# Two transformer layers: causal attention and gated FFN with quantised weights

A Trainium2 kernel in raw Bass, and a series of changes to it. Each change is traced through the code, then its result is given.

The kernel runs two layers over 1,024 tokens of 256 channels, each with a layer norm, causal attention with 16 heads, a second layer norm and a SiLU-gated feed-forward block. Outside attention, the tensor engine passes its results through two rings of four PSUM banks, whose jobs are numbered by `A_AT` and `B_AT`; the scalar engine drains ring A and the vector engine ring B, counted by `a_full`, `a_free`, `b_full` and `b_free`. Attention follows the static list `ORDER`: scores for the row maximum, a transpose (`turn`) of that maximum, exponentiated scores, and the product with `v1`. The sync queue stacks bf16 parts of q and k into `qS` and `kS` by way of DRAM, and the pool engine computes `rstd` and prepares the FFN weights. All five engines run their own streams, ordered only by explicit semaphore counts.

## The inputs

The reference program's inputs, by name, type and shape:

~~~text
L0_attn_x: float32 [1, 1024, 256]
L0_attn_Wq: float32 [256, 256]
L0_attn_bq: float32 [256]
L0_attn_Wk: float32 [256, 256]
L0_attn_bk: float32 [256]
L0_attn_Wv: float32 [256, 256]
L0_attn_bv: float32 [256]
L0_attn_Wo: float32 [256, 256]
L0_attn_bo: float32 [256]
L0_ffn_wq_gate: int32 [704, 256]
L0_ffn_s_gate: float32 [704]
L0_ffn_wq_up: int32 [704, 256]
L0_ffn_s_up: float32 [704]
L0_ffn_wq_down: int32 [256, 704]
L0_ffn_s_down: float32 [256]
L1_attn_Wq: float32 [256, 256]
L1_attn_Wk: float32 [256, 256]
L1_attn_Wv: float32 [256, 256]
L1_attn_Wo: float32 [256, 256]
L1_ffn_gate_w: float32 [256, 768]
L1_ffn_up_w: float32 [256, 768]
L1_ffn_down_w: float32 [768, 256]
L1_ffn_gate_scale: float32 [768]
L1_ffn_up_scale: float32 [768]
L1_ffn_down_scale: float32 [256]
~~~

## The kernel

This version passes the check below.

~~~python
from contextlib import ExitStack
import numpy as np
import concourse.bass as bass
from concourse import mybir
P = 128
T, C = 1024, 256
NH, HD = 16, 16
HID0, HID1 = 704, 768
NT = T // P
CH = 512
NC = T // CH
CJ = C // P
G = 4
NG = NH // G
TPC = CH // P
LAYERS = 2
HT = 6
NEG = -3.0e38
EPS = 1e-5
ZERO_POINT = 128.0
SCALE = float(HD) ** -0.5
F32, BF16, FP16, I32 = mybir.dt.float32, mybir.dt.bfloat16, mybir.dt.float16, mybir.dt.int32
ALU = mybir.AluOpType
ACT = mybir.ActivationFunctionType
AX_X = mybir.AxisListType.X
Q_PARTS = (0, 0, 0, 1, 1, 2)
K_PARTS = (0, 1, 2, 0, 1, 0)
QK_ROWS = len(Q_PARTS) * HD
ALIBI_ROWS = (3, 0)
MAX_ROWS = 2
K_MAX = [QK_ROWS + a for a in ALIBI_ROWS]
K_EXP = [k + MAX_ROWS for k in K_MAX]
def hid_rows(layer, ht):
    return min(P, (HID0, HID1)[layer] - ht * P)
def ring_a_jobs():
    jobs = []
    for L in range(LAYERS):
        jobs += [("xnT", L, t) for t in range(NT)]
        if L == 0:
            jobs += [("w1T", m) for m in range(4)]
            jobs += [(w, k) for w in ("gateT", "upT", "downT") for k in range(HT // 2)]
        jobs += [("onT", L, t) for t in range(NT)]
        if L == 0:
            jobs += [("ffnT", L, t) for t in range(NT)]
        jobs += [("gate", L, c, ht) for c in range(NC) for ht in range(HT)]
    return jobs
def ring_b_jobs():
    jobs = []
    for L in range(LAYERS):
        jobs += [("qk", L, mt, w, c) for mt in range(CJ) for w in range(2) for c in range(NC)]
        jobs += [("v", L, t) for t in range(NT)]
        for t in range(NT + 2):
            if t < NT:
                jobs.append(("on", L, t))
            if t >= 2:
                jobs.append(("wo", L, t - 2))
        if L == 1:
            jobs += [("ffnT", L, t) for t in range(NT)]
        jobs += [("up", L, c, ht) for c in range(NC) for ht in range(HT)]
        jobs += [("down", L, t) for t in range(NT)]
    return jobs
A_AT = {job: n for n, job in enumerate(ring_a_jobs())}
B_AT = {job: n for n, job in enumerate(ring_b_jobs())}
def max_items(c):
    items = []
    if c > 0:
        items += [(qt, 0, (h,), 0, CH * c) for qt in range(TPC) for h in range(G)]
    for qt in reversed(range(TPC)):
        keys = P * (qt + 1)
        per = CH // keys
        items += [(qt, 1, tuple(range(h, h + per)), CH * c, keys) for h in range(0, G, per)]
    return items
T_LAG = 3
LEAD = 22
RATIO = 3.6
def attention_order():
    entries = []
    waiting = []
    for cg in range(NC * NG):
        for n, it in enumerate(max_items(cg // NG)):
            entries.append(("max", cg, it))
            if waiting and n == T_LAG:
                entries.append(("turn", waiting.pop()))
        waiting.append(cg)
    entries.append(("turn", waiting.pop()))
    order, done = [], 0
    def upto(n):
        nonlocal done
        while done < min(n, len(entries)):
            order.append(entries[done])
            done += 1
    steps = exp_steps()
    turned = {e[1]: n + 1 for n, e in enumerate(entries) if e[0] == "turn"}
    for s, (cg, kt) in enumerate(steps):
        upto(max(int(LEAD + RATIO * s), turned[cg] + (3 if kt == 0 else 0)))
        order.append(("exp", s))
        if s >= 1:
            order.append(("pv", s - 1))
    upto(len(entries))
    order.append(("pv", len(steps) - 1))
    return order
def exp_steps():
    return [(cg, kt) for cg in range(NC * NG) for kt in range(TPC * (cg // NG + 1))]
STEPS = exp_steps()
ORDER = attention_order()
N_MAX = sum(e[0] in ("max", "turn") for e in ORDER)
LAST_STEP = {cg: max(s for s, x in enumerate(STEPS) if x[0] == cg) for cg in range(NC * NG)}
def step_span(s):
    cg, kt = STEPS[s]
    c, g = cg // NG, cg % NG
    return g, c, kt, max(kt * P - c * CH, 0), kt * P >= c * CH
def alibi_tail():
    bf16 = mybir.dt.np(BF16)
    start = 2.0 ** -0.5
    slopes = np.array([start * start ** i for i in range(NH)], np.float32)
    bias = slopes[:, None] * (np.arange(T, dtype=np.float32) - np.float32(T - 1))[None, :]
    rest = bias.astype(np.float32) / np.float32(SCALE)
    rows = []
    for _ in range(3):
        part = rest.astype(bf16)
        rows.append(part)
        rest = rest - part.astype(np.float32)
    rows += [np.ones((NH, T), bf16)] * MAX_ROWS
    return np.stack(rows)
def two_layer_kernel(nc, a, out, tail):
    with ExitStack() as ctx:
        def sb(name, shape, dt):
            return ctx.enter_context(nc.sbuf_tensor(name, shape, dt))
        def sem(name):
            return ctx.enter_context(nc.semaphore(name))
        ps = ctx.enter_context(nc.psum_tensor("ps", [P, 8, CH], F32))
        x = sb("x", [P, NT, C], F32)
        xn = sb("xn", [P, NT, C], F32)
        xnT = sb("xnT", [P, CJ, T], F32)
        xhl = xnT[:, :, :].bitcast(FP16).rearrange("p j (s t) -> p j s t", s=2)
        parts = sb("parts", [P, 4, 3, CH], BF16)
        rest = sb("rest", [P, 2, CH], F32)
        qS = sb("qS", [P, NH, T], BF16)
        kS = sb("kS", [P, NH, T], BF16)
        v1 = sb("v1", [P, NT, NH, 2 * HD], F32)
        prob = sb("prob", [P, 3, G, CH], F32)
        oT = sb("oT", [P, NG, T], F32)
        onT = sb("onT", [P, 2, CJ, P], F32)
        rec = sb("rec", [P, 2, NH], F32)
        mx = sb("mx", [P, 2, TPC, G, 2], F32)
        mm = sb("mm", [P, 2, TPC * G], F32)
        mneg = sb("mneg", [P, 2, 2, G, TPC], BF16)
        mT = sb("mT", [2 * G * TPC, 2, P], BF16)
        w0 = sb("w0", [P, 4, CJ, C], F32)
        w1r = oT[:, :, :].rearrange("p g t -> p (g t)")[:, 0:4 * CJ * C].rearrange(
            "p (m j i) -> p m j i", m=4, j=CJ)
        w1T = sb("w1T", [P, 4, CJ, C], F32)
        bqk = sb("bqk", [P, 2, CJ], F32)
        bv = sb("bv", [P, C], F32)
        bo = sb("bo", [P, C], F32)
        flat = prob[:, :, :, :].rearrange("p r g q -> p (r g q)")
        g0 = flat[:, 0:2 * HT * C].rearrange("p (m k i) -> p m k i", m=2, k=HT)
        d0 = flat[:, 2 * HT * C:2 * HT * C + CJ * HID0].rearrange("p (j i) -> p j i", j=CJ)
        s0 = sb("s0", [P, 2, HT], F32)
        sd0 = sb("sd0", [P, CJ], F32)
        gu0T = sb("gu0T", [P, 2, CJ, HID0], F32)
        d0T = sb("d0T", [P, HT, C], F32)
        w8 = gu0T[:, :, :, :].rearrange("p m j i -> p (m j i)")[:, 0:CJ * HID1]
        w8m = d0T[:, :, :].rearrange("p k i -> p (k i)")
        gu1 = sb("gu1", [P, 2, CJ, HID1], FP16)
        d1 = w0[:, :, :, :].rearrange("p m j i -> p (m j i)")[:, 0:HT * C].rearrange("p (k i) -> p k i", k=HT)
        s1 = sb("s1", [P, 2, HT], F32)
        sd1 = sb("sd1", [P, C], F32)
        stats = sb("stats", [P, NT, 6], F32)
        mv = sb("mv", [P, NT, 2], F32)
        ve = sb("ve", [P, NT], F32)
        rstd = sb("rstd", [P, NT], F32)
        nhalf = sb("nhalf", [P, NT], F32)
        ident = sb("ident", [P, P], F32)
        identb = sb("identb", [P, P], BF16)
        mask_q = sb("mask_q", [P, P], BF16)
        mask_k = sb("mask_k", [P, P], BF16)
        fT = qS[:, :, :].rearrange("p h t -> p (h t)").bitcast(F32)[:, 0:HT * T].rearrange(
            "p (k t) -> p k t", k=HT)
        sg = rest
        qk_dram = [nc.dram_tensor(f"qk_scratch{L}", [2, 3, C, T], BF16, kind="Internal").ap() for L in range(LAYERS)]
        m_dram = nc.dram_tensor("m_scratch", [LAYERS, NC * NG, 2 * G * TPC, P], BF16, kind="Internal").ap()
        x_in = [sem(f"x_in{h}") for h in range(2)]
        w0_in = sem("w0_in")
        b0_in = sem("b0_in")
        w1_in = sem("w1_in")
        ffn0_in = sem("ffn0_in")
        ffn1s_in = sem("ffn1s_in")
        w8_in = sem("w8_in")
        tail_in = sem("tail_in")
        a_full, a_free = sem("a_full"), sem("a_free")
        b_full, b_free = sem("b_full"), sem("b_free")
        s_full, s_free = sem("s_full"), sem("s_free")
        m_full, m_free = sem("m_full"), sem("m_free")
        pv_done, o_taken = sem("pv_done"), sem("o_taken")
        consts, consts_step = sem("consts"), sem("consts_step")
        stats_done, rstd_done, xn_done = sem("stats_done"), sem("rstd_done"), sem("xn_done")
        rstd_step = sem("rstd_step")
        dve_step = sem("dve_step")
        hi_done, mid_done, lo_done = sem("hi_done"), sem("mid_done"), sem("lo_done")
        saved = [sem(f"saved{k}") for k in range(4)]
        stacked = [sem(f"stacked{mt}") for mt in range(CJ)]
        mneg_done, mT_done, m_saved, m_stacked = sem("mneg_done"), sem("mT_done"), sem("m_saved"), sem("m_stacked")
        ones_k = sem("ones_k")
        ffn0_w, ffn0_d = sem("ffn0_w"), sem("ffn0_d")
        w8_exp, w8_round, w8_step = sem("w8_exp"), sem("w8_round"), sem("w8_step")
        x_biased = sem("x_biased")
        silu_done, f_done = sem("silu_done"), sem("f_done")
        fx_hi = sem("fx_hi")
        x_final = sem("x_final")
        stored = sem("stored")
        ctx.enter_context(nc.allow_non_contiguous_dma(reason="biases and scales, a few elements per partition"))
        block = ctx.enter_context(nc.Block())
        N_QK = CJ * 2 * NC
        N_STEP = len(STEPS)
        def attn_w(L, m):
            return w0[:, m] if L == 0 else w1T[:, m]
        @block.sync
        def _(sp):
            xin = a["L0_attn_x"].rearrange("o (t p) c -> p (o t) c", p=P)
            for h in range(2):
                sp.dma_start(x[:, 4 * h:4 * h + 4, :], xin[:, 4 * h:4 * h + 4, :]).then_inc(x_in[h], 16)
            sp.dma_start(kS[QK_ROWS:K_EXP[0], :, :], tail).then_inc(tail_in, 16)
            for m, n in enumerate(("Wq", "Wk", "Wv", "Wo")):
                sp.dma_start(w1r[:, m], a[f"L1_attn_{n}"].rearrange("(j p) i -> p j i", p=P)).then_inc(w1_in, 16)
            full = HID0 // P
            for m, n in enumerate(("gate", "up")):
                w = a[f"L0_ffn_wq_{n}"]
                sp.dma_start(g0[:, m, 0:full].bitcast(I32), w[0:full * P].rearrange("(k p) i -> p k i", p=P)).then_inc(ffn0_in, 16)
                sp.dma_start(g0[0:HID0 - full * P, m, full].bitcast(I32), w[full * P:HID0]).then_inc(ffn0_in, 16)
            sp.dma_start(d0[:, :, :].bitcast(I32), a["L0_ffn_wq_down"].rearrange("(j p) i -> p j i", p=P)).then_inc(ffn0_in, 16)
            for L in range(LAYERS):
                for mt in range(CJ):
                    for n in range(4):
                        job = L * N_QK + mt * 4 + n
                        w, c = n // NC, n % NC
                        sp.wait_ge(lo_done, job + 1)
                        dst = qk_dram[L][w, :, mt * P:(mt + 1) * P, c * CH:(c + 1) * CH].rearrange("s p t -> p s t")
                        sp.dma_start(dst, parts[:, n]).then_inc(saved[n], 16)
                    for n in range(4):
                        sp.wait_ge(saved[n], 16 * (L * CJ + mt + 1))
                    heads = NH // CJ
                    for w, (stack, order) in enumerate(((qS, Q_PARTS), (kS, K_PARTS))):
                        for r, part in enumerate(order):
                            src = qk_dram[L][w, part, mt * P:(mt + 1) * P, :].rearrange("(h d) t -> d h t", d=HD)
                            sp.dma_start(stack[r * HD:(r + 1) * HD, mt * heads:(mt + 1) * heads, :], src).then_inc(stacked[mt], 16)
                for cg in range(NC * NG):
                    c, g = cg // NG, cg % NG
                    n = L * NC * NG + cg
                    sp.wait_ge(mT_done, n + 1)
                    sp.dma_start(m_dram[L, cg], mT[:, cg % 2, :]).then_inc(m_saved, 16)
                    sp.wait_ge(m_saved, 16 * (n + 1))
                    dst = qS[K_MAX[L]:K_EXP[L], g * G:(g + 1) * G, c * CH:(c + 1) * CH]
                    src = m_dram[L, cg].rearrange("(s h t) q -> s h (t q)", s=2, h=G)
                    if n:
                        sp.wait_ge(m_stacked, 16 * n)
                    sp.dma_start(dst, src).then_inc(m_stacked, 16)
            yout = out.rearrange("o (t p) c -> p (o t) c", p=P)
            for t in range(NT):
                sp.wait_ge(x_final, t + 1)
                sp.dma_start(yout[:, t, :], x[:, t, :]).then_inc(stored, 16)
            sp.wait_ge(stored, 16 * NT)
        @block.gpsimd
        def _(pool):
            k = [0]
            def chain(ins):
                ins.then_inc(consts_step, 1)
                k[0] += 1
                pool.wait_ge(consts_step, k[0])
            nc.gpsimd.memset(nhalf[:], -0.5)
            nc.gpsimd.memset(ident[:], 0.0)
            nc.gpsimd.memset(identb[:], 0.0)
            nc.gpsimd.memset(mask_q[:], 0.0)
            chain(nc.gpsimd.memset(mask_k[:], 0.0))
            for m in (ident, identb):
                nc.gpsimd.affine_select(out=m[:], in_=m[:], compare_op=ALU.not_equal, fill=1.0, base=0,
                                        pattern=[[-1, P]], channel_multiplier=1)
            nc.gpsimd.affine_select(out=mask_q[:], in_=mask_q[:], compare_op=ALU.is_ge, fill=NEG, base=0,
                                    pattern=[[-1, P]], channel_multiplier=1)
            nc.gpsimd.affine_select(out=mask_k[:], in_=mask_k[:], compare_op=ALU.is_ge, fill=NEG, base=0,
                                    pattern=[[1, P]], channel_multiplier=-1).then_inc(consts, 1)
            def rstd_of(n):
                half = slice(4 * (n % 2), 4 * (n % 2) + 4)
                pool.wait_ge(stats_done, n + 1)
                nc.gpsimd.tensor_scalar(ve[:, half], mv[:, half, 1], EPS, None, ALU.add).then_inc(rstd_step, 1)
                pool.wait_ge(rstd_step, n + 1)
                nc.gpsimd.tensor_tensor(rstd[:, half], ve[:, half], nhalf[:, half], ALU.pow).then_inc(rstd_done, 1)
            rstd_of(0)
            rstd_of(1)
            pool.wait_ge(rstd_done, 2)
            chain(nc.gpsimd.memset(qS[QK_ROWS:QK_ROWS + ALIBI_ROWS[0], :, :], 1.0))
            nc.gpsimd.memset(v1[:, :, :, HD:2 * HD], 1.0).then_inc(consts, 1)
            pool.wait_ge(ffn0_in, 16 * 10)
            for m in range(2):
                for ht in range(HT):
                    r = hid_rows(0, ht)
                    w = g0[0:r, m, ht]
                    if m * HT + ht and (r < P or ht == 0):
                        pool.wait_ge(ffn0_w, m * HT + ht)
                    nc.gpsimd.tensor_scalar(w, w.bitcast(I32), -ZERO_POINT, s0[0:r, m, ht:ht + 1], ALU.add, ALU.mult).then_inc(ffn0_w, 1)
            pool.wait_ge(ffn0_w, 2 * HT)
            for j in range(CJ):
                nc.gpsimd.tensor_scalar(d0[:, j], d0[:, j].bitcast(I32), -ZERO_POINT, sd0[:, j:j + 1], ALU.add, ALU.mult).then_inc(ffn0_w, 1)
            pool.wait_ge(xn_done, NT)
            pool.wait_ge(b0_in, 16 * 4)
            for t in range(NT):
                nc.gpsimd.tensor_tensor(x[:, t], x[:, t], bo[:], ALU.add).then_inc(x_biased, 1)
            rstd_of(2)
            rstd_of(3)
            pool.wait_ge(b_full, B_AT["on", 0, 0] + 1)
            pool.wait_ge(rstd_done, 4)
            nc.gpsimd.memset(kS[K_MAX[1]:K_EXP[1], :, :], 1.0).then_inc(ones_k, 1)
            pool.wait_ge(ones_k, 1)
            rstd_of(4)
            rstd_of(5)
            pool.wait_ge(ffn1s_in, 16 * 3)
            w8_src = [a["L1_ffn_gate_w"].rearrange("(j p) i -> p j i", p=P),
                      a["L1_ffn_up_w"].rearrange("(j p) i -> p j i", p=P),
                      a["L1_ffn_down_w"].rearrange("(k p) i -> p k i", p=P)]
            for n in range(3):
                if n:
                    pool.wait_ge(w8_round, n)
                pool.dma_start(w8.rearrange("p (j i) -> p j i", j=w8_src[n].shape[1]), w8_src[n]).then_inc(w8_in, 16)
                pool.wait_ge(w8_exp, n + 1)
                chain(nc.gpsimd.tensor_scalar(w8m[:], w8m[:], 2.0 ** -6, 1.5 * 2.0 ** 20, ALU.max, ALU.mult))
                chain(nc.gpsimd.tensor_tensor(w8, w8, w8m[:], ALU.add))
                chain(nc.gpsimd.tensor_tensor(w8, w8, w8m[:], ALU.subtract))
                chain(nc.gpsimd.tensor_scalar(w8m[:], w8, 0.55 * 2.0 ** 120, 0.0, ALU.mult, ALU.mult))
                if n < 2:
                    dst = gu1[:, n].rearrange("p j i -> p (j i)")
                    nc.gpsimd.tensor_tensor(dst, w8, w8m[:], ALU.add).then_inc(w8_round, 1)
                else:
                    dst = d1[:, :, :].rearrange("p k i -> p (k i)")
                    chain(nc.gpsimd.tensor_tensor(dst, w8, w8m[:], ALU.add))
                    for ht in range(HT):
                        ins = nc.gpsimd.tensor_tensor(d1[:, ht], d1[:, ht], sd1[:], ALU.mult)
                    ins.then_inc(w8_round, 1)
            rstd_of(6)
            rstd_of(7)
        @block.tensor
        def _(pe):
            def take_a(job):
                n = A_AT[job]
                if n >= 4:
                    pe.wait_ge(a_free, n - 3)
                return ps[:, n % 4]
            def take_b(job):
                n = B_AT[job]
                if n >= 4:
                    pe.wait_ge(b_free, n - 3)
                return ps[:, 4 + n % 4]
            def ln_transposes(job, ln, L, take, full):
                for t in range(NT):
                    bank = take((job, L, t))
                    pe.wait_ge(xn_done, ln * NT + t + 1)
                    for j in range(CJ):
                        mmi = nc.tensor.transpose(bank[:, j * P:(j + 1) * P], xn[:, t, j * P:(j + 1) * P], ident[:])
                    mmi.then_inc(full, 1)
            def weight_transposes():
                pe.wait_ge(w1_in, 16 * 4)
                for m in range(4):
                    bank = take_a(("w1T", m))
                    for jo in range(CJ):
                        for ji in range(CJ):
                            mmi = nc.tensor.transpose(bank[:, ji * C + jo * P:ji * C + (jo + 1) * P],
                                                      w1r[:, m, jo, ji * P:(ji + 1) * P], ident[:])
                    mmi.then_inc(a_full, 1)
                for m, name in enumerate(("gateT", "upT")):
                    for k in range(HT // 2):
                        bank = take_a((name, k))
                        pe.wait_ge(ffn0_w, m * HT + 2 * k + 2)
                        for i in range(2):
                            r = hid_rows(0, 2 * k + i)
                            for j in range(CJ):
                                mmi = nc.tensor.transpose(bank[:, j * C + i * P:j * C + i * P + r],
                                                          g0[0:r, m, 2 * k + i, j * P:(j + 1) * P], ident[0:r, 0:r])
                        mmi.then_inc(a_full, 1)
                pe.wait_ge(ffn0_w, 2 * HT + CJ)
                for k in range(HT // 2):
                    bank = take_a(("downT", k))
                    for i in range(2):
                        r = hid_rows(0, 2 * k + i)
                        for j in range(CJ):
                            mmi = nc.tensor.transpose(bank[0:r, i * C + j * P:i * C + (j + 1) * P],
                                                      d0[:, j, (2 * k + i) * P:(2 * k + i) * P + r], ident[:])
                    mmi.then_inc(a_full, 1)
            def max_scores(L, n, cg, item):
                c, g = cg // NG, cg % NG
                qt, part, heads, key0, keys = item
                bank = ps[:, 4 + n % 2]
                q0 = c * CH + qt * P
                for i, h in enumerate(heads):
                    span = bank[:, i * keys:(i + 1) * keys]
                    mmi = nc.tensor.matmul(span, qS[0:K_MAX[L], g * G + h, q0:q0 + P],
                                           kS[0:K_MAX[L], g * G + h, key0:key0 + keys], start=True, stop=part == 0)
                    if part == 1:
                        mmi = nc.tensor.matmul(span[:, keys - P:keys], identb[:], mask_q[:], start=False, stop=True)
                mmi.then_inc(m_full, 1)
            def exp_scores(L, s):
                g, c, kt, off, diagonal = step_span(s)
                q0 = c * CH
                for pair in range(G // 2):
                    n = 2 * (L * N_STEP + s) + pair
                    if n >= 2:
                        pe.wait_ge(s_free, n - 1)
                    for i in range(2):
                        h = g * G + 2 * pair + i
                        bank = ps[:, 2 * (n % 2) + i]
                        mmi = nc.tensor.matmul(bank[:, off:CH], kS[0:K_EXP[L], h, kt * P:(kt + 1) * P],
                                               qS[0:K_EXP[L], h, q0 + off:q0 + CH], start=True, stop=not diagonal)
                        if diagonal:
                            mmi = nc.tensor.matmul(bank[:, off:off + P], identb[:], mask_k[:], start=False, stop=True)
                    mmi.then_inc(s_full, 1)
            def times_v(L, s):
                g, c, kt, off, _ = step_span(s)
                cg = STEPS[s][0]
                n = L * N_STEP + s
                pe.wait_ge(s_free, 2 * (n + 1))
                if kt == 0 and L * NC * NG + cg >= 2:
                    pe.wait_ge(o_taken, L * NC * NG + cg - 1)
                bank = ps[:, 6 + cg % 2]
                for h in range(G):
                    mmi = nc.tensor.matmul(bank[32 * h:32 * h + 32, off:CH], v1[:, kt, g * G + h, :],
                                           prob[:, n % 3, h, off:CH], start=kt == 0, stop=s == LAST_STEP[cg])
                mmi.then_inc(pv_done, 1)
            def attention(L):
                m_n = L * N_MAX
                pe.wait_ge(a_free, A_AT["onT", L, 0])
                pe.wait_ge(b_free, B_AT["on", L, 0])
                loaded = set()
                for entry in ORDER:
                    if entry[0] == "max":
                        _, cg, item = entry
                        mt = cg % NG // 2
                        if mt not in loaded:
                            pe.wait_ge(stacked[mt], 16 * 12 * (L + 1))
                            loaded.add(mt)
                        if m_n >= 2:
                            pe.wait_ge(m_free, m_n - 1)
                        max_scores(L, m_n, cg, item)
                        m_n += 1
                    elif entry[0] == "turn":
                        cg = entry[1]
                        pe.wait_ge(m_free, m_n - 1)
                        pe.wait_ge(mneg_done, L * NC * NG + cg + 1)
                        nc.tensor.transpose(ps[0:2 * G * TPC, 4 + m_n % 2, 0:P // 2].bitcast(BF16),
                                            mneg[:, cg % 2].rearrange("p s h t -> p (s h t)"), identb[:]).then_inc(m_full, 1)
                        m_n += 1
                    elif entry[0] == "exp":
                        cg, kt = STEPS[entry[1]]
                        if kt == 0:
                            pe.wait_ge(m_stacked, 16 * (L * NC * NG + cg + 1))
                        exp_scores(L, entry[1])
                    else:
                        times_v(L, entry[1])
            def out_projection(L):
                pe.wait_ge(m_free, (L + 1) * N_MAX)
                pe.wait_ge(o_taken, (L + 1) * NC * NG)
                pe.wait_ge(s_free, 2 * (L + 1) * N_STEP)
                for t in range(NT + 2):
                    if t < NT:
                        bank = take_b(("on", L, t))
                        for g in range(NG):
                            mmi = nc.tensor.transpose(bank[:, g * P:(g + 1) * P], oT[:, g, t * P:(t + 1) * P], ident[:])
                        mmi.then_inc(b_full, 1)
                    if 1 <= t <= NT:
                        bank = take_a(("onT", L, t - 1))
                        pe.wait_ge(b_free, B_AT["on", L, t - 1] + 1)
                        for j in range(CJ):
                            mmi = nc.tensor.transpose(bank[:, j * P:(j + 1) * P], xn[:, t - 1, j * P:(j + 1) * P], ident[:])
                        mmi.then_inc(a_full, 1)
                    if t >= 2:
                        bank = take_b(("wo", L, t - 2))
                        pe.wait_ge(a_free, A_AT["onT", L, t - 2] + 1)
                        for j in range(CJ):
                            mmi = nc.tensor.matmul(bank[:, 0:C], onT[:, t % 2, j], attn_w(L, 3)[:, j, :], start=j == 0, stop=j == CJ - 1)
                        mmi.then_inc(b_full, 1)
            def ffn(L):
                for c in range(NC):
                    for ht in range(HT):
                        r = hid_rows(L, ht)
                        for m, (name, take, full) in enumerate((("gate", take_a, a_full), ("up", take_b, b_full))):
                            bank = take((name, L, c, ht))
                            if L == 0 and ht == 0:
                                pe.wait_ge(a_free, A_AT["ffnT", L, (c + 1) * TPC - 1] + 1)
                            if L == 1 and ht == 0:
                                pe.wait_ge(b_free, B_AT["ffnT", L, (c + 1) * TPC - 1] + 1)
                            if L == 0:
                                for j in range(CJ):
                                    mmi = nc.tensor.matmul(bank[0:r, :], gu0T[:, m, j, ht * P:ht * P + r],
                                                           xnT[:, j, c * CH:(c + 1) * CH], start=j == 0, stop=j == CJ - 1)
                            else:
                                for j in range(CJ):
                                    for s in range(2):
                                        mmi = nc.tensor.matmul(bank[:, :], gu1[:, m, j, ht * P:(ht + 1) * P],
                                                               xhl[:, j, s, c * CH:(c + 1) * CH],
                                                               start=j + s == 0, stop=j == CJ - 1 and s == 1)
                            mmi.then_inc(full, 1)
                for t in range(NT):
                    bank = take_b(("down", L, t))
                    pe.wait_ge(f_done, (L * NC + t // TPC + 1) * HT)
                    if L == 1 and t == 0:
                        pe.wait_ge(w8_round, 3)
                    for ht in range(HT):
                        r = hid_rows(L, ht)
                        w = d0T if L == 0 else d1
                        mmi = nc.tensor.matmul(bank[:, 0:C], fT[0:r, ht, t * P:(t + 1) * P], w[0:r, ht, :],
                                               start=ht == 0, stop=ht == HT - 1)
                    mmi.then_inc(b_full, 1)
            pe.wait_ge(consts, 1)
            for L in range(LAYERS):
                ln_transposes("xnT", 2 * L, L, take_a, a_full)
                if L == 0:
                    pe.wait_ge(w0_in, 16 * 4)
                for mt in range(CJ):
                    for w in range(2):
                        for c in range(NC):
                            bank = take_b(("qk", L, mt, w, c))
                            pe.wait_ge(a_free, A_AT["xnT", L, (c + 1) * TPC - 1] + 1)
                            for j in range(CJ):
                                mmi = nc.tensor.matmul(bank[:, :], attn_w(L, w)[:, j, mt * P:(mt + 1) * P],
                                                       xnT[:, j, c * CH:(c + 1) * CH], start=j == 0, stop=j == CJ - 1)
                            mmi.then_inc(b_full, 1)
                if L == 0:
                    pe.wait_ge(consts, 2)
                for t in range(NT):
                    bank = take_b(("v", L, t))
                    for j in range(CJ):
                        mmi = nc.tensor.matmul(bank[:, 0:C], xnT[:, j, t * P:(t + 1) * P], attn_w(L, 2)[:, j, :],
                                               start=j == 0, stop=j == CJ - 1)
                    mmi.then_inc(b_full, 1)
                if L == 0:
                    weight_transposes()
                    pe.wait_ge(tail_in, 16)
                else:
                    pe.wait_ge(ones_k, 1)
                attention(L)
                out_projection(L)
                ln_transposes("ffnT", 2 * L + 1, L, take_a if L == 0 else take_b, a_full if L == 0 else b_full)
                if L == 1:
                    pe.wait_ge(w8_round, 2)
                ffn(L)
        @block.scalar
        def _(act):
            for m, n in enumerate(("Wq", "Wk", "Wv", "Wo")):
                act.dma_start(w0[:, m], a[f"L0_attn_{n}"].rearrange("(j p) o -> p j o", p=P)).then_inc(w0_in, 16)
            for m, n in enumerate(("bq", "bk")):
                act.dma_start(bqk[:, m], a[f"L0_attn_{n}"].rearrange("(j p) -> p j", p=P)).then_inc(b0_in, 16)
            act.dma_start(bv[:], a["L0_attn_bv"].unsqueeze(0).to_broadcast([P, C])).then_inc(b0_in, 16)
            act.dma_start(bo[:], a["L0_attn_bo"].unsqueeze(0).to_broadcast([P, C])).then_inc(b0_in, 16)
            full = HID0 // P
            for m, n in enumerate(("gate", "up")):
                s = a[f"L0_ffn_s_{n}"]
                act.dma_start(s0[:, m, 0:full], s[0:full * P].rearrange("(k p) -> p k", p=P)).then_inc(ffn0_in, 16)
                act.dma_start(s0[0:HID0 - full * P, m, full:full + 1], s[full * P:HID0].unsqueeze(1)).then_inc(ffn0_in, 16)
                act.dma_start(s1[:, m], a[f"L1_ffn_{n}_scale"].rearrange("(k p) -> p k", p=P)).then_inc(ffn1s_in, 16)
            act.dma_start(sd0[:], a["L0_ffn_s_down"].rearrange("(j p) -> p j", p=P)).then_inc(ffn0_in, 16)
            act.dma_start(sd1[:], a["L1_ffn_down_scale"].unsqueeze(0).to_broadcast([P, C])).then_inc(ffn1s_in, 16)
            def bank_a(job):
                n = A_AT[job]
                act.wait_ge(a_full, n + 1)
                return ps[:, n % 4]
            def drain_transposed(job, L):
                for t in range(NT):
                    bank = bank_a((job, L, t))
                    nc.scalar.copy(xnT[:, :, t * P:(t + 1) * P], bank[:, 0:C].rearrange("p (j t) -> p j t", j=CJ)).then_inc(a_free, 1)
            def qk_parts(L):
                for n in range(N_QK + 1):
                    if n < N_QK:
                        mt, w, c = n // 4, n // 2 % 2, n % 2
                        job = B_AT["qk", L, mt, w, c]
                        act.wait_ge(b_full, job + 1)
                        if L * N_QK + n >= 4:
                            act.wait_ge(saved[n % 4], 16 * (L * CJ + mt))
                        bias = bqk[:, w, mt:mt + 1] if L == 0 else 0.0
                        nc.scalar.activation(parts[:, n % 4, 0], ps[:, 4 + job % 4], ACT.Identity, bias=bias).then_inc(hi_done, 1)
                    if n >= 1:
                        m = n - 1
                        act.wait_ge(b_free, B_AT["qk", L, m // 4, m // 2 % 2, m % 2] + 1)
                        nc.scalar.copy(parts[:, m % 4, 1], rest[:, m % 2]).then_inc(mid_done, 1)
            for L in range(LAYERS):
                drain_transposed("xnT", L)
                if L == 0:
                    act.wait_ge(b0_in, 16 * 4)
                qk_parts(L)
                if L == 0:
                    for m in range(4):
                        bank = bank_a(("w1T", m))
                        nc.scalar.copy(w1T[:, m].rearrange("p j o -> p (j o)"), bank).then_inc(a_free, 1)
                    for m, name in enumerate(("gateT", "upT")):
                        for k in range(HT // 2):
                            bank = bank_a((name, k))
                            w = hid_rows(0, 2 * k) + hid_rows(0, 2 * k + 1)
                            nc.scalar.copy(gu0T[:, m, :, 2 * k * P:2 * k * P + w],
                                           bank.rearrange("p (j o) -> p j o", j=CJ)[:, :, 0:w]).then_inc(a_free, 1)
                    for k in range(HT // 2):
                        bank = bank_a(("downT", k))
                        r = hid_rows(0, 2 * k + 1)
                        if r == P:
                            nc.scalar.copy(d0T[:, 2 * k:2 * k + 2].rearrange("p k o -> p (k o)"), bank).then_inc(a_free, 1)
                        else:
                            nc.scalar.copy(d0T[:, 2 * k], bank[:, 0:C])
                            nc.scalar.copy(d0T[0:r, 2 * k + 1], bank[0:r, C:2 * C]).then_inc(a_free, 1)
                for s in range(N_STEP):
                    off = step_span(s)[3]
                    n = L * N_STEP + s
                    if n >= 3:
                        act.wait_ge(pv_done, n - 2)
                    for pair in range(G // 2):
                        m = 2 * n + pair
                        act.wait_ge(s_full, m + 1)
                        nc.scalar.activation(prob[:, n % 3, 2 * pair:2 * pair + 2, off:CH],
                                             ps[:, 2 * (m % 2):2 * (m % 2) + 2, off:CH], ACT.Exp, scale=SCALE).then_inc(s_free, 1)
                for t in range(NT):
                    bank = bank_a(("onT", L, t))
                    if t >= 2:
                        act.wait_ge(b_full, B_AT["wo", L, t - 2] + 1)
                    nc.scalar.copy(onT[:, t % 2].rearrange("p j q -> p (j q)"), bank[:, 0:C]).then_inc(a_free, 1)
                if L == 0:
                    drain_transposed("ffnT", L)
                else:
                    for t in range(NT):
                        job = B_AT["ffnT", L, t]
                        act.wait_ge(b_full, job + 1)
                        nc.scalar.copy(xhl[:, :, 0, t * P:(t + 1) * P],
                                       ps[:, 4 + job % 4, 0:C].rearrange("p (j t) -> p j t", j=CJ)).then_inc(fx_hi, 1)
                    act.wait_ge(ffn1s_in, 16 * 3)
                for c in range(NC):
                    for ht in range(HT):
                        r = hid_rows(L, ht)
                        n = (L * NC + c) * HT + ht
                        bank = bank_a(("gate", L, c, ht))
                        if n >= 2:
                            act.wait_ge(f_done, n - 1)
                        scale = 1.0 if L == 0 else s1[:, 0, ht:ht + 1]
                        nc.scalar.activation(sg[0:r, n % 2], bank[0:r], ACT.Silu, scale=scale).then_inc(a_free, 1)
        @block.vector
        def _(dve):
            k = [0]
            def chain(ins):
                ins.then_inc(dve_step, 1)
                k[0] += 1
            def settle():
                dve.wait_ge(dve_step, k[0])
            def bank_b(job):
                n = B_AT[job]
                dve.wait_ge(b_full, n + 1)
                return ps[:, 4 + n % 4]
            def ln_stats(t):
                chain(nc.vector.bn_stats(stats[:, t], x[:, t]))
                settle()
                ins = nc.vector.bn_aggr(mv[:, t], stats[:, t])
                if t % 4 == 3:
                    ins.then_inc(stats_done, 1)
            def ln_normalise(ln):
                for half in range(2):
                    dve.wait_ge(rstd_done, 2 * ln + half + 1)
                    dve.wait_ge(stats_done, 2 * ln + half + 1)
                    for t in range(4 * half, 4 * half + 4):
                        nc.vector.tensor_scalar(xn[:, t], x[:, t], mv[:, t, 0:1], rstd[:, t:t + 1],
                                                ALU.subtract, ALU.mult).then_inc(xn_done, 1)
            def round_w8(n):
                dve.wait_ge(w8_in, 16 * (n + 1))
                if n:
                    dve.wait_ge(w8_round, n)
                nc.vector.tensor_scalar(w8m[:].bitcast(I32), w8.bitcast(I32), 0x7F800000, None, ALU.bitwise_and).then_inc(w8_exp, 1)
            def add_to_x(job, L, t, last=False):
                bank = bank_b((job, L, t))
                ins = nc.vector.tensor_tensor(x[:, t], bank[:, 0:C], x[:, t], ALU.add)
                return ins
            def attention(L):
                m_n = L * N_MAX
                left = {}
                for entry in ORDER:
                    if entry[0] == "max":
                        _, cg, (qt, part, heads, key0, keys) = entry
                        slot = cg % 2
                        dve.wait_ge(m_full, m_n + 1)
                        src = ps[:, 4 + m_n % 2, 0:len(heads) * keys].rearrange("p (h k) -> p h k", h=len(heads))
                        ins = nc.vector.tensor_reduce(mx[:, slot, qt, heads[0]:heads[-1] + 1, part], src, AX_X, ALU.max)
                        ins.then_inc(m_free, 1)
                        m_n += 1
                        left[cg] = left.get(cg, len(max_items(cg // NG))) - 1
                        if left[cg] == 0:
                            negate_max(L, cg, m_n)
                    elif entry[0] == "turn":
                        n = L * NC * NG + entry[1]
                        dve.wait_ge(m_full, m_n + 1)
                        if n >= 2:
                            dve.wait_ge(m_saved, 16 * (n - 1))
                        nc.vector.tensor_copy(mT[:, entry[1] % 2], ps[0:2 * G * TPC, 4 + m_n % 2, 0:P // 2].bitcast(BF16)).then_inc(mT_done, 1)
                        dve.wait_ge(mT_done, n + 1)
                        nc.vector.engine_nop().then_inc(m_free, 1)
                        m_n += 1
                        if L == 1 and entry[1] in (3, 4):
                            round_w8(entry[1] - 2)
                    elif entry[0] == "pv" and entry[1] == LAST_STEP[STEPS[entry[1]][0]]:
                        cg = STEPS[entry[1]][0]
                        dve.wait_ge(pv_done, L * N_STEP + entry[1] + 1)
                        c, g = cg // NG, cg % NG
                        nc.vector.tensor_copy(oT[:, g, c * CH:(c + 1) * CH], ps[:, 6 + cg % 2]).then_inc(o_taken, 1)
            def negate_max(L, cg, m_n):
                slot = cg % 2
                dve.wait_ge(m_free, m_n)
                both = mx[:, slot].rearrange("p t h s -> p (t h) s")
                if cg >= NG:
                    chain(nc.vector.tensor_tensor(mm[:, slot], both[:, :, 0], both[:, :, 1], ALU.max))
                    settle()
                    top = mm[:, slot].rearrange("p (t h) -> p h t", h=G)
                else:
                    top = both[:, :, 1].rearrange("p (t h) -> p h t", h=G)
                chain(nc.vector.tensor_scalar(mneg[:, slot, 0], top, -1.0, None, ALU.mult))
                settle()
                nc.vector.scalar_tensor_tensor(mneg[:, slot, 1], top, -1.0, mneg[:, slot, 0],
                                               ALU.mult, ALU.subtract).then_inc(mneg_done, 1)
            for h in range(2):
                dve.wait_ge(x_in[h], 16)
                for t in range(4 * h, 4 * h + 4):
                    ln_stats(t)
            for L in range(LAYERS):
                ln_normalise(2 * L)
                if L == 0:
                    dve.wait_ge(b0_in, 16 * 4)
                for n in range(N_QK + 1):
                    if n < N_QK:
                        mt, w, c = n // 4, n // 2 % 2, n % 2
                        bank = bank_b(("qk", L, mt, w, c))
                        dve.wait_ge(hi_done, L * N_QK + n + 1)
                        if L * N_QK + n >= 2:
                            dve.wait_ge(lo_done, L * N_QK + n - 1)
                        bias = bqk[:, w, mt:mt + 1] if L == 0 else 0.0
                        nc.vector.scalar_tensor_tensor(rest[:, n % 2], bank, bias, parts[:, n % 4, 0],
                                                       ALU.add, ALU.subtract).then_inc(b_free, 1)
                    if n >= 1:
                        m = n - 1
                        dve.wait_ge(mid_done, L * N_QK + m + 1)
                        nc.vector.tensor_tensor(parts[:, m % 4, 2], rest[:, m % 2], parts[:, m % 4, 1], ALU.subtract).then_inc(lo_done, 1)
                for t in range(NT):
                    bank = bank_b(("v", L, t))[:, 0:C].rearrange("p (h d) -> p h d", h=NH)
                    if L == 0:
                        ins = nc.vector.tensor_tensor(v1[:, t, :, 0:HD], bank, bv[:].rearrange("p (h d) -> p h d", h=NH), ALU.add)
                    else:
                        ins = nc.vector.tensor_copy(v1[:, t, :, 0:HD], bank)
                    ins.then_inc(b_free, 1)
                if L == 1:
                    round_w8(0)
                attention(L)
                if L == 0:
                    dve.wait_ge(x_biased, NT)
                for t in range(NT + 2):
                    if t < NT:
                        bank = bank_b(("on", L, t)).rearrange("p (h d) -> p h d", h=NH)
                        chain(nc.vector.reciprocal(rec[:, t % 2].unsqueeze(2), bank[:, :, HD:HD + 1]))
                        settle()
                        nc.vector.tensor_tensor(xn[:, t].rearrange("p (h d) -> p h d", h=NH), bank[:, :, 0:HD],
                                                rec[:, t % 2].unsqueeze(2).to_broadcast([P, NH, HD]), ALU.mult).then_inc(b_free, 1)
                    if t >= 2:
                        add_to_x("wo", L, t - 2).then_inc(b_free, 1)
                        dve.wait_ge(b_free, B_AT["wo", L, t - 2] + 1)
                        ln_stats(t - 2)
                ln_normalise(2 * L + 1)
                if L == 1:
                    for t in range(NT):
                        bank = bank_b(("ffnT", L, t))[:, 0:C].rearrange("p (j t) -> p j t", j=CJ)
                        dve.wait_ge(fx_hi, t + 1)
                        nc.vector.tensor_tensor(xhl[:, :, 1, t * P:(t + 1) * P], bank, xhl[:, :, 0, t * P:(t + 1) * P],
                                                ALU.subtract).then_inc(b_free, 1)
                for c in range(NC):
                    for ht in range(HT):
                        r = hid_rows(L, ht)
                        n = (L * NC + c) * HT + ht
                        bank = bank_b(("up", L, c, ht))
                        dve.wait_ge(a_free, A_AT["gate", L, c, ht] + 1)
                        f = fT[0:r, ht, c * CH:(c + 1) * CH]
                        if L == 0:
                            ins = nc.vector.tensor_tensor(f, bank[0:r], sg[0:r, n % 2], ALU.mult)
                        else:
                            ins = nc.vector.scalar_tensor_tensor(f, bank[0:r], s1[:, 1, ht:ht + 1], sg[:, n % 2], ALU.mult, ALU.mult)
                        ins.then_inc(f_done, 1)
                        dve.wait_ge(f_done, n + 1)
                        nc.vector.engine_nop().then_inc(b_free, 1)
                for t in range(NT):
                    ins = add_to_x("down", L, t)
                    if L == 0:
                        ins.then_inc(b_free, 1)
                        dve.wait_ge(b_free, B_AT["down", L, t] + 1)
                        ln_stats(t)
                    else:
                        ins.then_inc(x_final, 1)
                        if t < NT - 4:
                            dve.wait_ge(x_final, t + 1)
                            nc.vector.engine_nop().then_inc(b_free, 1)
_INS = ["L0_attn_x", "L0_attn_Wq", "L0_attn_bq", "L0_attn_Wk", "L0_attn_bk", "L0_attn_Wv", "L0_attn_bv", "L0_attn_Wo",
        "L0_attn_bo", "L0_ffn_wq_gate", "L0_ffn_s_gate", "L0_ffn_wq_up", "L0_ffn_s_up", "L0_ffn_wq_down",
        "L0_ffn_s_down", "L1_attn_Wq", "L1_attn_Wk", "L1_attn_Wv", "L1_attn_Wo", "L1_ffn_gate_w", "L1_ffn_up_w",
        "L1_ffn_down_w", "L1_ffn_gate_scale", "L1_ffn_up_scale", "L1_ffn_down_scale"]
def kernel(**inputs):
    import concourse.bacc as bacc
    from concourse.bass_utils import run_bass_kernel_spmd
    nc = bacc.Bacc("TRN2", target_bir_lowering=False, num_devices=1)
    arrays, aps = {}, {}
    for name in _INS:
        arr = np.ascontiguousarray(inputs[name])
        arrays[f"in_{name}"] = arr
        aps[name] = nc.dram_tensor(f"in_{name}", arr.shape, mybir.dt.from_np(arr.dtype), kind="ExternalInput").ap()
    arrays["alibi_tail"] = alibi_tail()
    tail = nc.dram_tensor("alibi_tail", arrays["alibi_tail"].shape, BF16, kind="ExternalInput").ap()
    out = nc.dram_tensor("out", (1, T, C), F32, kind="ExternalOutput").ap()
    two_layer_kernel(nc, aps, out, tail)
    r = run_bass_kernel_spmd(nc, [arrays], core_ids=[0])
    return r.results[0]["out"]
~~~

## The check

Each version is built for the chip and then run in the instruction-level simulator with its race detector on. The run must end, and the outputs must be finite and agree with the reference within bounds. A version can fail by a data race (a PSUM bank conflict among them), a semaphore race, a deadlock, NaN or inf, wrong values, a read of memory that it has not written, or a refusal by the build. The simulator fills memory that was never written with NaN and refuses most reads of bytes that still belong to an earlier tile.

## Change 1, to the kernel above

~~~diff
--- before.py
+++ after.py
@@ -160,10 +160,10 @@
         sd0 = sb("sd0", [P, CJ], F32)
         gu0T = sb("gu0T", [P, 2, CJ, HID0], F32)
         d0T = sb("d0T", [P, HT, C], F32)
-        w8 = gu0T[:, :, :, :].rearrange("p m j i -> p (m j i)")[:, 0:CJ * HID1]
-        w8m = d0T[:, :, :].rearrange("p k i -> p (k i)")
+        w8 = oT[:, :, :].rearrange("p g t -> p (g t)")[:, 0:CJ * HID1]
+        w8m = sb("w8m", [P, CJ * HID1], F32)
         gu1 = sb("gu1", [P, 2, CJ, HID1], FP16)
-        d1 = w0[:, :, :, :].rearrange("p m j i -> p (m j i)")[:, 0:HT * C].rearrange("p (k i) -> p k i", k=HT)
+        d1 = sb("d1", [P, HT, C], F32)
         s1 = sb("s1", [P, 2, HT], F32)
         sd1 = sb("sd1", [P, C], F32)
         stats = sb("stats", [P, NT, 6], F32)
@@ -177,10 +177,10 @@
         mask_k = sb("mask_k", [P, P], BF16)
         fT = qS[:, :, :].rearrange("p h t -> p (h t)").bitcast(F32)[:, 0:HT * T].rearrange(
             "p (k t) -> p k t", k=HT)
-        sg = rest
+        sg = sb("sg", [P, 2, CH], F32)
         qk_dram = [nc.dram_tensor(f"qk_scratch{L}", [2, 3, C, T], BF16, kind="Internal").ap() for L in range(LAYERS)]
         m_dram = nc.dram_tensor("m_scratch", [LAYERS, NC * NG, 2 * G * TPC, P], BF16, kind="Internal").ap()
-        x_in = [sem(f"x_in{h}") for h in range(2)]
+        x_in = sem("x_in")
         w0_in = sem("w0_in")
         b0_in = sem("b0_in")
         w1_in = sem("w1_in")
~~~

The change places `w8` over `oT`, gives `w8m`, `d1` and `sg` their own SBUF tensors, and makes `x_in` one semaphore instead of a list of two. Two things are to be checked: whether all the SBUF tensors together fit in a partition, and whether every use of `x_in` in the sync and vector blocks agrees with its new definition.

`sb` allocates the SBUF tensors in code order. Up to `d0T` they take 202,952 bytes per partition: 32,768 each for `qS` and `kS`, 24,576 for `prob`, 16,384 each for `v1` and `oT`, 12,288 for `parts`, 11,264 for `gu0T`, 6,144 for `d0T` and 50,376 for the smaller ones. The new `w8m` holds `CJ * HID1` = 1,536 floats, 6,144 bytes, which makes 209,096. The Trainium skill's page "SBUF — State Buffer" gives about 208 KiB, 212,992 bytes, as usable. The next tensor, `gu1`, needs 2 × 2 × 768 fp16 values, 6,144 bytes, and at most 3,896 are left. The allocation of `gu1` cannot be met, with `d1` and `sg` still to follow.

`x_in = sem("x_in")` is now one semaphore, while the sync block still writes `.then_inc(x_in[h], 16)` and the vector block `dve.wait_ge(x_in[h], 16)`. Both index a list that is gone, which is a second fault. The blocks are traced after all the `sb` calls, so the build stops at `gu1` first.

Verdict: the build refuses it.

Result: the version was refused by the build.

~~~text
AssertionError: ran out of SBUF while allocating tensor gu1 (dt.float16[128, 2, 2, 768]); need 6144B, have 3680B (base=225664, top=229344)
  line 809, in kernel: two_layer_kernel(nc, aps, out, tail)
  line 165, in two_layer_kernel: gu1 = sb("gu1", [P, 2, CJ, HID1], FP16)
  line 128, in sb: return ctx.enter_context(nc.sbuf_tensor(name, shape, dt))
~~~

## Change 2, to the kernel above

~~~diff
--- before.py
+++ after.py
@@ -295,10 +295,7 @@
                 for ht in range(HT):
                     r = hid_rows(0, ht)
                     w = g0[0:r, m, ht]
-                    if m * HT + ht and (r < P or ht == 0):
-                        pool.wait_ge(ffn0_w, m * HT + ht)
                     nc.gpsimd.tensor_scalar(w, w.bitcast(I32), -ZERO_POINT, s0[0:r, m, ht:ht + 1], ALU.add, ALU.mult).then_inc(ffn0_w, 1)
-            pool.wait_ge(ffn0_w, 2 * HT)
             for j in range(CJ):
                 nc.gpsimd.tensor_scalar(d0[:, j], d0[:, j].bitcast(I32), -ZERO_POINT, sd0[:, j:j + 1], ALU.add, ALU.mult).then_inc(ffn0_w, 1)
             pool.wait_ge(xn_done, NT)
~~~

The change removes the pool's waits on `ffn0_w` between the `tensor_scalar` instructions that dequantise `g0`, and the one before those on `d0`. Two things are to be checked: whether each `ffn0_w` count awaited in `weight_transposes` implies that the slices read next are written, and whether no pool instruction of the sequence depends on bytes that another one writes.

The pool adds 1 to `ffn0_w` for each of 12 slices of `g0`, slice `m * HT + ht` being the one that raises it to `m * HT + ht + 1`, and then 1 for each of two slices of `d0`. The Trainium skill's page "GPSIMD Engine Reference" states that each Q7 core starts an instruction after its share of the one before, and that completion needs all eight cores, idle ones included. A count of N therefore means that the first N slices are written, also where `ht` = 5 covers only 64 partitions. `weight_transposes` waits for `m * HT + 2 * k + 2` before it reads slices `2 * k` and `2 * k + 1`, and for `2 * HT + CJ` = 14 before `d0`.

Each `tensor_scalar` reads and writes its own slice in place: 256 columns of `g0`, or 704 of `d0`. `g0` ends at column 3,072 of `flat`, where `d0` begins. `s0` and `sd0` are only read, and their loads are among the ten behind `16 * 10`. All start at partition 0, so core k keeps to partitions 16k to 16k + 15. No instruction here touches bytes another one writes, and the removed waits ordered no dependency.

Verdict: it passes the check.

Result: the version passed the check.

## Change 3, to the kernel above

~~~diff
--- before.py
+++ after.py
@@ -147,23 +147,21 @@
         mneg = sb("mneg", [P, 2, 2, G, TPC], BF16)
         mT = sb("mT", [2 * G * TPC, 2, P], BF16)
         w0 = sb("w0", [P, 4, CJ, C], F32)
-        w1r = oT[:, :, :].rearrange("p g t -> p (g t)")[:, 0:4 * CJ * C].rearrange(
-            "p (m j i) -> p m j i", m=4, j=CJ)
+        w1r = sb("w1r", [P, 4, CJ, C], F32)
         w1T = sb("w1T", [P, 4, CJ, C], F32)
         bqk = sb("bqk", [P, 2, CJ], F32)
         bv = sb("bv", [P, C], F32)
         bo = sb("bo", [P, C], F32)
-        flat = prob[:, :, :, :].rearrange("p r g q -> p (r g q)")
-        g0 = flat[:, 0:2 * HT * C].rearrange("p (m k i) -> p m k i", m=2, k=HT)
-        d0 = flat[:, 2 * HT * C:2 * HT * C + CJ * HID0].rearrange("p (j i) -> p j i", j=CJ)
+        g0 = sb("g0", [P, 2, HT, C], F32)
+        d0 = sb("d0", [P, CJ, HID0], F32)
         s0 = sb("s0", [P, 2, HT], F32)
         sd0 = sb("sd0", [P, CJ], F32)
         gu0T = sb("gu0T", [P, 2, CJ, HID0], F32)
         d0T = sb("d0T", [P, HT, C], F32)
-        w8 = gu0T[:, :, :, :].rearrange("p m j i -> p (m j i)")[:, 0:CJ * HID1]
-        w8m = d0T[:, :, :].rearrange("p k i -> p (k i)")
+        w8 = oT[:, :, :].rearrange("p g t -> p (g t)")[:, 0:CJ * HID1]
+        w8m = sb("w8m", [P, CJ * HID1], F32)
         gu1 = sb("gu1", [P, 2, CJ, HID1], FP16)
-        d1 = w0[:, :, :, :].rearrange("p m j i -> p (m j i)")[:, 0:HT * C].rearrange("p (k i) -> p k i", k=HT)
+        d1 = sb("d1", [P, HT, C], F32)
         s1 = sb("s1", [P, 2, HT], F32)
         sd1 = sb("sd1", [P, C], F32)
         stats = sb("stats", [P, NT, 6], F32)
~~~

The change gives `w1r`, `g0`, `d0`, `w8m` and `d1` SBUF tensors of their own and places `w8` over `oT`. Two things are to be checked: whether the rounding of `w8` and the writes of `oT` in the second layer's `attention` never need the same bytes at once, and whether all the SBUF tensors together fit in a partition.

`w8` now covers the first `CJ * HID1` = 1,536 floats of `oT`, which are `oT[:, 0, :]` and `oT[:, 1, 0:512]`. In the second layer `round_w8(1)` runs at the `turn` of group 3, max and turn entry 52 of `ORDER`. Group 0's output is copied into `oT[:, 0, 0:512]` after 36 such entries. The pool's load for `n` = 2 waits for `w8_round` at 2, which needs `round_w8(1)`, so it writes over that output. No line holds this load until `out_projection` has read `oT`. The two uses need the same bytes at once.

The tensors up to `w0` take 175,232 bytes per partition. `w1r` and `w1T` add 8,192 each, `bqk`, `bv` and `bo` 2,064, `g0` 12,288, `d0` 5,632, and `s0` with `sd0` 56, which makes 211,656. About 208 KiB, 212,992 bytes, are usable, so at most 1,336 remain. The next tensor, `gu0T`, needs 2 × 2 × 704 × 4 = 11,264 bytes. The build stops at `gu0T`, before `w8` is even defined, so the overlap with `oT` is never executed.

Verdict: the build refuses it.

Result: the version was refused by the build.

~~~text
AssertionError: ran out of SBUF while allocating tensor gu0T (dt.float32[128, 2, 2, 704]); need 11264B, have 1144B (base=228200, top=229344)
  line 807, in kernel: two_layer_kernel(nc, aps, out, tail)
  line 159, in two_layer_kernel: gu0T = sb("gu0T", [P, 2, CJ, HID0], F32)
  line 128, in sb: return ctx.enter_context(nc.sbuf_tensor(name, shape, dt))
~~~

## Change 4, to the kernel above

~~~diff
--- before.py
+++ after.py
@@ -252,8 +252,6 @@
                     sp.wait_ge(m_saved, 16 * (n + 1))
                     dst = qS[K_MAX[L]:K_EXP[L], g * G:(g + 1) * G, c * CH:(c + 1) * CH]
                     src = m_dram[L, cg].rearrange("(s h t) q -> s h (t q)", s=2, h=G)
-                    if n:
-                        sp.wait_ge(m_stacked, 16 * n)
                     sp.dma_start(dst, src).then_inc(m_stacked, 16)
             yout = out.rearrange("o (t p) c -> p (o t) c", p=P)
             for t in range(NT):
~~~

The change removes the sync block's wait on `m_stacked` before each DMA that copies `m_dram` into `qS`. Two things are to be checked: whether `m_stacked` at `16 * (L * NC * NG + cg + 1)` implies, where the tensor block waits, that the rows for `cg` have landed, and whether DMAs into `qS` that may be in flight together write disjoint bytes.

The tensor block waits for `16 * (L * NC * NG + cg + 1)` at the `exp` entry of `cg` with `kt == 0`. The next group's copy needs one more `mT_done`, and so that group's `turn` on the tensor queue. In `ORDER` the first `exp` entries of groups 0 to 6 follow 22, 36, 50, 65, 83, 111 and 139 max and turn entries; the turns of groups 1 to 7 are entries 28, 40, 52, 80, 108, 136 and 160. Group 7's wait precedes every turn of the second layer. Each wait is passed before the next turn is issued, so no later copy can contribute to the awaited count, and reaching it means that the rows for `cg` have landed.

The same chain leaves at most one such copy in flight, which is all that the removed wait enforced. Each copy writes `qS[K_MAX[L]:K_EXP[L]` rows, 99 to 100 in the first layer and 96 to 97 in the second, at its own four heads and 512 columns. The stacking DMAs write six blocks of `HD` = 16 rows, 0 to 95, so they share no byte with a copy.

Verdict: it passes the check.

Result: the version passed the check.
